# A change to a kernel

A Trainium2 kernel in raw Bass. Each change is traced through the code before it is run; then its result is given, and at the end why.

## The inputs

From the reference program:

~~~python
kernel_name = 'mk_vit_tower_cls_d1_tok_img256_r4_c111fc'
~~~

The reference program's inputs, by name, type and shape:

~~~text
x: float32 [128, 64, 64, 3]
cls_tok: float32 [1, 1, 64]
L0_tok_fc0_w: float32 [3, 32]
L0_tok_fc0_b: float32 [32]
L0_tok_ln0_g: float32 [32]
L0_tok_ln0_b: float32 [32]
L0_tok_w1r: float32 [4, 32, 32, 12, 12]
L0_tok_w1i: float32 [4, 32, 32, 12, 12]
L0_tok_w2r: float32 [4, 32, 32, 12, 12]
L0_tok_w2i: float32 [4, 32, 32, 12, 12]
L0_tok_conv_w: float32 [4, 32, 32]
L0_tok_conv_b: float32 [4, 32]
L0_tok_ln_g: float32 [4, 32]
L0_tok_ln_b: float32 [4, 32]
L0_tok_fc1_w: float32 [32, 128]
L0_tok_fc1_b: float32 [128]
L0_tok_fc2_w: float32 [128, 64]
L0_tok_fc2_b: float32 [64]
L0_tok_fc3_w: float32 [64, 1]
L0_tok_fc3_b: float32 [1]
L0_attn_W_xproj: float32 [64, 64]
L0_attn_W_xbproj: float32 [16, 64]
L0_attn_W_dt: float32 [64, 16]
L0_attn_b_dt: float32 [64]
L0_attn_A_log: float32 [64, 16]
L0_attn_D_skip: float32 [64]
L0_attn_W_out: float32 [64, 64]
L0_ffn_ln1_w: float32 [64]
L0_ffn_ln2_w: float32 [64]
L0_ffn_wq: float32 [64, 64]
L0_ffn_wk: float32 [32, 64]
L0_ffn_wv: float32 [32, 64]
L0_ffn_wo: float32 [64, 64]
L0_ffn_router_w: float32 [8, 64]
L0_ffn_w1: float32 [8, 170, 64]
L0_ffn_w2: float32 [8, 64, 170]
L0_ffn_w3: float32 [8, 170, 64]
~~~

## The kernel

This version passes the check below. Parts that the changes do not touch are left out, as marked.

~~~python
from contextlib import ExitStack
import concourse.bass as bass
import numpy as np
from concourse import mybir
F32 = mybir.dt.float32
ACT = mybir.ActivationFunctionType
ALU = mybir.AluOpType
AX = mybir.AxisListType
NI = 128
S = 64
C = 32
LAYERS = 4
# ... lines 13 to 16 left out
PX = 2048
CH = 512
# ... lines 19 to 36 left out
    ga = np.kron(np.eye(2), bx.T)
# ... lines 38 to 72 left out
def build_tokenizer(nc, io, place, h0, debug=None):
    pairs = NI // 2
    halves = pairs // 2
    with ExitStack() as ctx:
        def sb(name, shape):
            return ctx.enter_context(nc.sbuf_tensor("sb_" + name, shape, F32))
        def sem(name):
            return ctx.enter_context(nc.semaphore(name))
        table = sb("table", [128, max(p[2] for p in place.values())])
        def const(name):
            r, a, b = place[name]
            return table[0:r, a:b]
# ... lines 85 to 100 left out
        ones = sb("ones", [128, 128])
        gain = sb("gain", [128, 1])
# ... lines 103 to 108 stand in the diff
        fc3_bias = sb("fc3_bias", [128, 1])
        act_in = [sb(f"act_in{p}", [128, PX]) for p in range(2)]
        z_in = [sb(f"z_in{p}", [4 * B24, 2 * 8 * T26]) for p in range(2)]
        v_sb = sb("v_sb", [116, 1024])
        zeros = sb("zeros", [128, CH])
        square = [sb(f"square{p}", [128, 16 * (C + 1)]) for p in range(2)]
# ... lines 115 to 118 left out
        act_px = [sb(f"act_px{p}", [128, CH]) for p in range(2)]
        minus_half = sb("minus_half", [128, 16])
        unit = [sb(f"unit{p}", [128, CH]) for p in range(2)]
        act_out = [sb(f"act_out{p}", [128, PX]) for p in range(2)]
        pix = [sb(f"pix{p}", [128, PX]) for p in range(2)]
        f1_sb = sb("f1_sb", [128, 32 * T26])
# ... lines 125 to 132 stand in the diff
        w_mix = [sb(f"w_mix{p}", [128, NK * MODE]) for p in range(2)]
# ... lines 134 to 136 left out
        H = [ctx.enter_context(nc.psum_tensor(f"H{j}", [128, CH], F32)) for j in range(4)]
        TC = ctx.enter_context(nc.psum_tensor("TC", [128, CH], F32))
        TP = ctx.enter_context(nc.psum_tensor("TP", [128, CH], F32))
        M = [ctx.enter_context(nc.psum_tensor(f"M{j}", [128, CH], F32)) for j in range(2)]
        table_in = sem("table_in")
        param_in = sem("param_in")
        layer_in = sem("layer_in")
# ... lines 144 to 148 left out
        zl = [sem(f"z_loaded{p}") for p in range(2)]
        st_a = [sem(f"act_stored{p}") for p in range(2)]
        st_x = [sem(f"f2_stored{p}") for p in range(2)]
        st_h = [sem(f"head_stored{p}") for p in range(2)]
        a_done = sem("stepA_done")
        v_ready = sem("v_ready")
# ... lines 155 to 158 left out
        unit_ready = sem("unit_ready")
        tc_ready = sem("tc_ready")
        act_ready = sem("act_ready")
# ... lines 162 to 180 left out
        fc1_done = sem("fc1_done")
        fc1_act = sem("fc1_act")
# ... lines 183 to 197 stand in the diff
            if first:
                at_least(e, h_ready, 8 * P + 4 * p - 4)
                e.dma_start(image_in[p][:, :], images[n]).then_inc(ld[p], 16)
                return
            at_least(e, h_ready, 8 * P + 4 * p - 4)
            e.dma_start(act_in[p][:, :], act_d[n]).then_inc(ld[p], 16)
            for i in range(2):
                e.dma_start(z_in[p][:, :].rearrange("q (g i m) -> q i g m", g=8, i=2)[:, i],
# ... lines 206 to 213 stand in the diff
            e.wait_ge(f2_ready, 2 * P + p + 1)
# ... lines 215 to 221 stand in the diff
            return (g0 + j - lag, 1 - p, j - lag + 4) if back else None
        def pe_mid(e, P, p, front, back, first, layer):
            it = 2 * P + p
            g0 = 4 * it
            def inverse_x():
                e.wait_ge(ld[p] if first else zl[p], 16 * (P + 1) if first else 32 * (P - halves + 1))
                at_least(e, f1_ready, 2 * (it - 1))
                gb = const("gb").rearrange("q (h t n) -> q t h n", h=2, t=2)
# ... lines 230 to 240 left out
            def conv(j):
                if j == 0:
                    e.wait_ge(ld[p], 16 * (P + 1))
                    e.wait_ge(y_s, 48 * (layer + 1))
                at_least(e, unit_ready, g0 + j - 3)
                for u in range(4):
                    b = 4 * j + u
                    e.matmul(H[j][:, 128 * u:128 * u + 128], act_in[p][:, 128 * b:128 * b + 128],
                             conv_block[:, :], start=(u == 0), stop=False, skip_group_check=True)
            def inverse_y(j):
                if j == 0:
                    e.wait_ge(v_ready, 2 * it + 2)
                if first:
                    at_least(e, unit_ready, g0 + j - 3)
                    e.matmul(H[j][:, :], image_t[:, 128 * (j // 2):128 * (j // 2) + 128],
                             fc0_block[:, 512 * (j % 2):512 * (j % 2) + 512],
                             start=True, stop=True).then_inc(h_ready, 1)
                    return
                at = 64 * (j % 2)
                e.matmul(H[j][:, :], const("ga")[at:at + 52, :], v_sb[at:at + 52, CH * (j // 2):CH * (j // 2) + CH],
                         start=False, stop=True, skip_group_check=True).then_inc(h_ready, 1)
            def to_channels(c, q, k):
                e.wait_ge(px_ready, c + 1)
                at_least(e, act_ready, c)
                for u in range(4):
                    mm = e.transpose(TC[:, 128 * u:128 * u + 128], act_px[k % 2][:, 128 * u:128 * u + 128],
                                     const("ident"))
                mm.then_inc(tc_ready, 1)
# ... lines 269 to 306 left out
            def squares(j):
                e.wait_ge(h_ready, g0 + j + 1)
                at_least(e, var_ready, g0 + j - 1)
                e.activation(square[j % 2][:, :].rearrange("p (y c) -> p y c", c=C + 1)[:, :, 0:C],
                             H[j][:, :].rearrange("p (y c) -> p y c", c=C), ACT.Square,
                             scale=float(C) ** -0.5).then_inc(sq_ready, 1)
            def gelus(c, q, k):
                e.wait_ge(affine_ready, c + 1)
                at_least(e, tc_ready, c - 1)
                e.activation(act_px[k % 2][:, :], unit[k % 2][:, :], gelu).then_inc(px_ready, 1)
                if k == 0:
                    at_least(e, f1_done, 2 * (it - 1))
                dst = pix[q][:, :].rearrange("p (c x) -> p c x", c=16)[:, :, 32 * k:32 * k + 32]
                e.activation(dst, unit[k % 2][:, :].rearrange("p (x c) -> p c x", c=16), gelu).then_inc(pix_ready, 1)
            def channels_out(c, q, k):
                e.wait_ge(tc_ready, c + 1)
                if k == 0:
                    at_least(e, st_a[q], 16 * P)
                e.activation(act_out[q][:, 512 * k:512 * k + 512], TC[:, :], ACT.Copy).then_inc(act_ready, 1)
# ... lines 326 to 350 left out
        def dve_mid(e, P, p, front, back, first):
            it = 2 * P + p
            g0 = 4 * it
            def variance(j):
                e.wait_ge(sq_ready, g0 + j + 1)
                e.tensor_reduce(var[j][:, :], square[j % 2][:, :].rearrange("p (y c) -> p y c", c=C + 1), AX.X,
                                ALU.add).then_inc(var_ready, 1)
            def normal(c, k):
                rows = unit[k % 2][:, :].rearrange("p (y c) -> p y c", c=C)
                e.wait_ge(rstd_ready, c + 1)
                at_least(e, pix_ready, c - 1)
                e.tensor_tensor(rows, H[k][:, :].rearrange("p (y c) -> p y c", c=C),
                                rstd[k][:, :].unsqueeze(2).to_broadcast([128, 16, C]), ALU.mult).then_inc(unit_ready, 1)
                e.wait_ge(unit_ready, c + 1)
                e.tensor_tensor(rows, rows, gain_row[:, :].unsqueeze(1).to_broadcast([128, 16, C]),
                                ALU.mult).then_inc(scaled, 1)
                e.wait_ge(scaled, c + 1)
                e.tensor_tensor(rows, rows, shift_row[:, :].unsqueeze(1).to_broadcast([128, 16, C]),
                                ALU.add).then_inc(affine_ready, 1)
# ... lines 370 to 376 left out
            for j in range(4):
                if front and j == 2:
                    normal(g0, 0)
                if front and j % 2 == 0:
                    variance(j)
                    variance(j + 1)
                if front and j == 3:
# ... lines 384 to 569 stand in the diff
                return
# ... lines 571 to 591 stand in the diff
        def sp_mix_load(e, m, p, layer):
            q, ky = 2 * m + p, 2 * m + p
            if not (isinstance(m, int) and m == 0):
# ... lines 595 to 689 left out
        def dve_layer(e, n):
# ... lines 691 to 695 left out
            e.tensor_copy(conv_col[:, :], TP[:, 0:C]).then_inc(conv_set, 1)
            e.wait_ge(conv_set, 4 * n + 3)
            e.tensor_tensor(conv_block[:, :].rearrange("p (g o) -> p g o", g=4),
                            const("maskc").rearrange("p (g o) -> p g o", g=4),
                            conv_col[:, :].unsqueeze(1).to_broadcast([128, 4, C]), ALU.mult).then_inc(conv_set, 1)
        def pe_layer(e, n):
# ... lines 702 to 717 stand in the diff
            fori = e.Fori
            e.dma_start(table[:, :], io["tables"]).then_inc(table_in, 16)
            e.dma_start(fc0_rows[0:3, :], io["fc0_w"]).then_inc(param_in, 16)
            e.dma_start(fc0_rows[3:4, :], io["fc0_b"].unsqueeze(0)).then_inc(param_in, 16)
            e.wait_ge(set_up, 5)
            for g in range(4):
                e.dma_start(fc1_rep[32 * g:32 * g + 32, :], io["fc1_w"]).then_inc(param_in, 16)
# ... lines 725 to 762 left out
            def layer_body(layer, last):
# ... lines 764 to 770 left out
                one_pass(False, last, halves * (layer + 1))
            one_pass(True, False, 0)
            with fori(0, LAYERS - 1) as layer:
# ... lines 774 to 780 stand in the diff
            e.wait_ge(table_in, 16)
            e.wait_ge(set_up, 5)
            for bank in (*M, TP):
# ... lines 784 to 796 stand in the diff
                with fori(1, NY // 2 - 1) as m:
                    for p in range(2):
                        pe_mix(e, m, p, layer, True)
# ... lines 800 to 808 stand in the diff
        @block.scalar
        def _(e):
            fori = e.Fori
# ... lines 812 to 819 stand in the diff
                with fori(1, NY // 2) as m:
                    for p in range(2):
                        act_mix(e, m, p, layer)
# ... lines 823 to 829 stand in the diff
        @block.vector
        def _(e):
            fori = e.Fori
# ... lines 833 to 840 left out
            e.tensor_reduce(fc0_mean[:, :], fc0_rows[:, :], AX.X, ALU.add).then_inc(set_up, 1)
            e.wait_ge(set_up, 4)
            e.scalar_tensor_tensor(out=fc0_center[:, :], in0=fc0_mean[:, 0:1].to_broadcast([4, C]), scalar=-1.0 / C,
                                   in1=fc0_rows[:, :], op0=ALU.mult, op1=ALU.add).then_inc(set_up, 1)
            e.wait_ge(prep_pe, 1)
            e.tensor_copy(fc0_rep[:, :], TP[0:97, 0:C]).then_inc(set_up, 1)
            e.wait_ge(set_up, 6)
# ... lines 848 to 858 stand in the diff
                    if more:
                        dve_center(e, m + 1, 0, layer)
                    dve_mix(e, m, 1, layer)
                dve_center(e, 0, 0, layer)
                two_ky(0, True)
                with fori(1, NY // 2 - 1) as m:
# ... lines 865 to 872 stand in the diff
        @block.gpsimd
        def _(e):
# ... lines 875 to 886 stand in the diff
R = 16
NH, HD, NKV = 4, 16, 2
NE = 8
HID = 170
PARTS = 3
HP = -(-HID // PARTS)
Q = 4
GI = 2 * Q
TOK = Q * T
# ... lines 896 to 909 left out
    t["heads"] = np.tile(np.kron(np.eye(NH), np.ones((HD, 1))), (2, 1)) * HD ** -0.5
# ... lines 911 to 915 left out
    at, place, cols = 0, {}, []
# ... lines 917 to 961 left out
        rows = np.zeros((NE, PARTS * HP, D), np.float32)
        rows[:, :HID] = w
        rows = rows.reshape(NE, PARTS, HP, D)
# ... lines 965 to 975 left out
def build_block(nc, io, tplace, wplace, eplace, h0, out):
    groups = NI // GI
    with ExitStack() as ctx:
        def sb(name, shape):
            return ctx.enter_context(nc.sbuf_tensor("blk_" + name, shape, F32))
        def sem(name):
            return ctx.enter_context(nc.semaphore("b_" + name))
# ... lines 983 to 985 left out
        def const(name):
            r, a, b = tplace[name]
            return tables[0:r, a:b]
        def wt(name):
            r, a, b = wplace[name]
            return weights[0:r, a:b]
# ... lines 992 to 998 left out
        wk_rot = sb("wk_rot", [128, 128])
# ... lines 1000 to 1006 stand in the diff
        log = sb("log", [128, TOK])
# ... lines 1008 to 1024 left out
        h1 = sb("h1", [128, TOK])
# ... lines 1026 to 1034 left out
        v_sb = sb("v", [T, GI * D])
# ... lines 1036 to 1042 left out
        st = [sb(f"st{k}", [T, GI]) for k in range(6)]
        silu = [sb(f"silu{p}", [2 * HP, TOK]) for p in range(2)]
        hid = [[sb(f"hid{p}{k}", [2 * HP, TOK]) for k in range(PARTS)] for p in range(2)]
        acc = sb("acc", [T, GI * D])
        part = sb("part", [T, GI * D])
        res = sb("res", [128, TOK])
# ... lines 1049 to 1055 stand in the diff
            p_turned=GI, p_copied=GI, yv=1, y_norm=1, y_turned=1, y_copied=1, wo=1, x2=1, router=1, gate=21,
            gate_exp=1, up=PARTS * NE, silu=PARTS * NE, hidden=PARTS * NE, down=NE, gated=NE, summed=NE - 1, residual=1, res_turned=1,
            fin=1)
        sig = {name: sem(name) for name in PER}
        loaded = sem("weights_loaded")
        experts_in = sem("experts_loaded")
        rows_in = sem("rows_in")
        stored = sem("stored")
        prep = sem("prepared")
        prep_pe = sem("prepared_pe")
        prep_act = sem("prepared_act")
        def wait(e, name, g, c=None):
            e.wait_ge(sig[name], PER[name] * g + (PER[name] if c is None else c))
# ... lines 1069 to 1075 stand in the diff
        @block.sync
        def _(e):
# ... lines 1078 to 1092 stand in the diff
            store(groups - 2)
            store(groups - 1)
            e.wait_ge(stored, 16 * groups)
        SLOTS = PARTS * (NE + 1)
# ... lines 1097 to 1105 left out
        def _(e):
            e.wait_ge(loaded, 32)
            e.matmul(B[0][:, 0:128], wt("wxr"), wt("wdt"), start=True, stop=True)
# ... lines 1109 to 1115 stand in the diff
                wait(e, "square", g, SQUARED[k] + 1)
                e.matmul(B[2][:, 0:TOK], const("mean"), sqr[:, :], start=True, stop=True).then_inc(sig["variance"], 1)
            def experts_slot(g, n):
                x, k = n // PARTS, n % PARTS
                if x < NE:
# ... lines 1121 to 1125 left out
                    one, two = pair_of(n)
# ... lines 1127 to 1142 left out
                if n == SLOTS - 1:
                    wait(e, "gated", g)
                    for q in range(Q):
                        mm = e.matmul(B[7][0:T, 128 * q:128 * q + 128], res[:, T * q:T * q + T], const("ident"),
# ... lines 1147 to 1158 stand in the diff
                e.matmul(B[0][:, 0:TOK], w_delta[:, :], xn[:, :], start=True, stop=True)
                e.matmul(B[1][:, 0:TOK], w_delta_b[:, :], xf[:, :], start=True, stop=True)
                e.matmul(B[2][:, 0:TOK], wt("wx"), xn[:, :], start=True, stop=True).then_inc(sig["proj"], 1)
                wait(e, "bc", g)
                def spread(row, bank):
# ... lines 1164 to 1319 left out
        def _(e):
            e.wait_ge(prep_pe, 1)
            for k, w in enumerate((w_delta, w_delta_b, wq_rot, wk_rot)):
                e.tensor_copy(w[:, :], B[k][:, 0:128]).then_inc(prep, 1)
            e.tensor_scalar(wskip[:, :], wt("wout"), wt("d_skip"), None, ALU.mult).then_inc(prep, 1)
            e.wait_ge(prep_act, 1)
            e.tensor_scalar(neg_a[:, :], neg_a[:, :], -1.0, None, ALU.mult).then_inc(prep, 1)
            for row in range(3 * NS):
                cp = e.tensor_copy(select[:, 128 * row:128 * row + 128].rearrange("p (i d) -> p i d", i=2),
# ... lines 1329 to 1334 stand in the diff
                    e.tensor_tensor(cen[:, :], src[:, :], B[1][:, 0:TOK], ALU.subtract).then_inc(sig["cen"], 1)
                    src = cen
                if k == 2:
                    e.tensor_tensor(y1[:, :], rs[:, :], rs[:, :], ALU.mult).then_inc(sig["ratio"], 1)
                    wait(e, "ratio", g, 1)
                    e.tensor_tensor(y1[:, :], y1[:, :], B[2][:, 0:TOK], ALU.mult).then_inc(sig["ratio"], 1)
                    wait(e, "ratio", g, 2)
                    e.tensor_scalar(ve[:, :], y1[:, :], eps, None, ALU.add).then_inc(sig["var_eps"], 1)
                else:
                    wait(e, "variance", g, SQUARED[k] + 1)
                    e.tensor_scalar(ve[:, :], B[2][:, 0:TOK], eps, None, ALU.add).then_inc(sig["var_eps"], 1)
                wait(e, "guess", g, k + 1)
                e.tensor_tensor(y1[:, :], y0[:, :], y0[:, :], ALU.mult).then_inc(sig["newton"], 1)
                wait(e, "newton", g, 3 * k + 1)
                e.tensor_tensor(rs[:, :], y1[:, :], ve[:, :], ALU.mult).then_inc(sig["newton"], 1)
                wait(e, "newton", g, 3 * k + 2)
                e.tensor_scalar(y1[:, :], rs[:, :], -0.5, 1.5, ALU.mult, ALU.add).then_inc(sig["newton"], 1)
                wait(e, "newton", g, 3 * k + 3)
                e.tensor_tensor(rs[:, :], y1[:, :], y0[:, :], ALU.mult).then_inc(sig["scale"], 1)
# ... lines 1354 to 1374 left out
            def experts_slot(g, n):
# ... lines 1376 to 1378 left out
                if x < NE:
                    wait(e, "silu", g, n + 1)
                    e.tensor_tensor(hid[x % 2][k][:, :], silu[n % 2][:, :], B[pair_of(n)[1]][0:2 * HP, 0:TOK],
                                    ALU.mult).then_inc(sig["hidden"], 1)
                if n == SLOTS - 1:
                    gated(g, NE - 1)
                    wait(e, "res_turned", g)
                    if isinstance(g, int) and g > 0:
# ... lines 1387 to 1398 stand in the diff
                wait(e, "soft_mag", g)
                for k in range(2):
                    e.tensor_scalar(pos[k][:, :], B[k][:, 0:TOK], wt("b_dt"), 0.0, ALU.add, ALU.max)\
# ... lines 1402 to 1438 left out
                e.tensor_tensor(h1[:, :], h_in[:, :], B[2][:, 0:TOK], ALU.add).then_inc(sig["h1"], 1)
# ... lines 1440 to 1500 left out
                def step(ins):
                    count[0] += 1
                    ins.then_inc(sig["gate"], 1)
                    wait(e, "gate", g, count[0])
# ... lines 1505 to 1555 left out
    h0 = nc.dram_tensor("tokens", (NI, S, S), F32).ap()
# ... lines 1557 to 1581 left out
~~~

## The check

Each version is built for the chip and then run in the instruction-level simulator with its race detector on. The run must end, and the outputs must be finite and agree with the reference within bounds. A version can fail by a data race, a semaphore race, a deadlock, NaN or inf, wrong values, a read of memory that it has not written, or a refusal by the build. The simulator fills memory that was never written with NaN and refuses most reads of bytes that still belong to an earlier tile.

## Change 1, to the kernel above

~~~diff
--- before.py
+++ after.py
@@ -103,6 +103,8 @@
         shift = sb("shift", [128, 1])
         fc1_rep = sb("fc1_rep", [128, 128])
         fc1_bias = sb("fc1_bias", [128, 1])
+        fc1_scaled = sb("fc1_scaled", [128, 128])
+        fc1_shifted = sb("fc1_shifted", [128, 1])
         fc2_w = sb("fc2_w", [128, 64])
         fc2_bias = sb("fc2_bias", [128, 1])
         fc3_pad = sb("fc3_pad", [128, 32])
@@ -125,8 +127,7 @@
         f2_sb = [sb(f"f2_sb{p}", [112, 16 * T26]) for p in range(2)]
         dense1 = [sb(f"dense1_{p}", [128, CH]) for p in range(4)]
         dense2 = [sb(f"dense2_{p}", [128, CH]) for p in range(4)]
-        head_rows = sb("head_rows", [128, CH])
-        head = [sb(f"head{p}", [128, S]) for p in range(2)]
+        head_rows = [sb(f"head_rows{h}", [128, CH]) for h in range(2)]
         w_raw = [sb(f"w_raw{p}", [128, NK * C]) for p in range(2)]
         w_sum = [sb(f"w_sum{p}", [128, NK]) for p in range(2)]
         w_cen = [sb(f"w_cen{p}", [128, NK * C]) for p in range(2)]
@@ -183,15 +184,15 @@
         fc2_done = sem("fc2_done")
         fc2_act = sem("fc2_act")
         fc3_done = sem("fc3_done")
-        head_copied = sem("head_copied")
-        head_turned = sem("head_turned")
+        fold_pe = sem("fold_pe")
+        fold_set = sem("fold_set")
         head_ready = sem("head_ready")
         def at_least(eng, s, n):
             if not isinstance(n, int) or n > 0:
                 eng.wait_ge(s, n)
         images = io["x"].rearrange("(n i) h w c -> n (i h) (w c)", i=2)
         y_view = y_d.rearrange("(n i) q f -> n q i f", i=2)
-        heads = h0.rearrange("(n i) x y -> n (i x) y", i=2)
+        heads = h0.rearrange("n x y -> (n x y)").rearrange("(n h w v f) -> n h v w f", h=2, w=4, v=2, f=CH)
         x_view = x_d.rearrange("(n i) y m -> n i y m", i=2)
         GROUPS = [(0, 4), (4, 4), (8, 4), (12, 1)]
         def sp_load(e, P, p, n, first):
@@ -206,8 +207,10 @@
                             y_d[n * 2 + i].rearrange("q (g m) -> q g m", g=8)).then_inc(zl[p], 16)
         def sp_store(e, P, p, n, last):
             if last:
-                e.wait_ge(head_ready, 8 * (P - 4 * halves) + 4 * p + 4)
-                e.dma_start(heads[n], head[p][:, :]).then_inc(st_h[p], 16)
+                for half in range(2):
+                    e.wait_ge(head_ready, 2 * n + half + 1)
+                    for v in range(2):
+                        e.dma_start(heads[n][half, v], head_rows[half][v:128:32, :]).then_inc(st_h[half], 16)
                 return
             e.wait_ge(act_ready, 8 * P + 4 * p + 4)
             e.dma_start(act_d[n], act_out[p][:, :]).then_inc(st_a[p], 16)
@@ -215,7 +218,8 @@
             for i in range(2):
                 e.dma_start(x_d[n * 2 + i].rearrange("y (b m) -> (y b) m", b=4),
                             f2_sb[p][64 * i:64 * i + 48, :]).then_inc(st_x[p], 16)
-        HEAD0 = 4 * LAYERS * pairs
+        PAIRS0 = LAYERS * pairs
+        HEAD0 = 4 * PAIRS0
         def behind(g0, p, j, lag, front, back):
             if j >= lag:
                 return (g0 + j - lag, p, j - lag) if front else None
@@ -384,186 +388,203 @@
                     normal(g0 + 1, 1)
                 if back and j == 3:
                     spectrum()
-        def pe_last(e, P, p, front, back, layer):
+        FC1 = (M[0], M[1], TP, H[3])
+        def pe_last(e, P, p, front, back, back2, layer):
             it = 2 * P + p
             g0 = 4 * it
-            def bank(j):
-                return H[j % 2]
-            def inverse_x():
-                e.wait_ge(zl[p], 32 * (P - halves + 1))
+            local = it - PAIRS0
+            def inverse_x(u):
+                if u == 0:
+                    e.wait_ge(zl[p], 32 * (P - halves + 1))
+                    at_least(e, head_ready, 2 * local - 3)
+                else:
+                    e.wait_ge(v_ready, 2 * it + 1)
                 gb = const("gb").rearrange("q (h t n) -> q t h n", h=2, t=2)
-                for u in range(2):
-                    if back:
-                        e.wait_ge(fc1_act, 4 * (g0 - HEAD0 - 4) + 3 + u)
-                    for g in range(4):
-                        z = z_in[p][:, 52 * (4 * u + g):52 * (4 * u + g) + 52]
-                        for t in range(2):
-                            mm = e.matmul(M[u][64 * t:64 * t + 52, 128 * g:128 * g + 128], z, gb[:, t], start=True,
-                                          stop=True, skip_group_check=True)
-                    mm.then_inc(a_done, 1)
+                for g in range(4):
+                    z = z_in[p][:, 52 * (4 * u + g):52 * (4 * u + g) + 52]
+                    for t in range(2):
+                        mm = e.matmul(H[2][64 * t:64 * t + 52, 128 * g:128 * g + 128], z, gb[:, t], start=True,
+                                      stop=True, skip_group_check=True)
+                mm.then_inc(a_done, 1)
             def conv(j):
-                at_least(e, unit_ready, g0 + j - 1)
                 if j == 0:
                     e.wait_ge(ld[p], 16 * (P + 1))
                     e.wait_ge(y_s, 48 * (layer + 1))
+                at_least(e, unit_ready, g0 + j - 1)
                 for u in range(4):
                     b = 4 * j + u
-                    e.matmul(bank(j)[:, 128 * u:128 * u + 128], act_in[p][:, 128 * b:128 * b + 128],
+                    e.matmul(H[j % 2][:, 128 * u:128 * u + 128], act_in[p][:, 128 * b:128 * b + 128],
                              conv_block[:, :], start=(u == 0), stop=False, skip_group_check=True)
             def inverse_y(j):
                 if j == 0:
                     e.wait_ge(v_ready, 2 * it + 2)
                 at = 64 * (j % 2)
-                e.matmul(bank(j)[:, :], const("ga")[at:at + 52, :], v_sb[at:at + 52, CH * (j // 2):CH * (j // 2) + CH],
+                e.matmul(H[j % 2][:, :], const("ga")[at:at + 52, :], v_sb[at:at + 52, CH * (j // 2):CH * (j // 2) + CH],
                          start=False, stop=True, skip_group_check=True).then_inc(h_ready, 1)
-            def to_channels(c, q, k):
+            def to_channels(c, k):
                 e.wait_ge(unit_ready, c + 1)
                 at_least(e, act_ready, c)
                 for u in range(4):
                     mm = e.transpose(TC[:, 128 * u:128 * u + 128], unit[k % 2][:, 128 * u:128 * u + 128],
                                      const("ident"))
                 mm.then_inc(tc_ready, 1)
-            def dense1_of(w, c, q, k, j):
-                n = c - HEAD0
-                for v in range(2):
-                    at_least(e, fc1_act, 4 * n + 2 * w + v - 1)
-                    if w == 0 and v == 0:
-                        e.wait_ge(act_ready, c + 1)
-                        if j == 0 and front:
-                            e.wait_ge(v_ready, 2 * it + 2)
-                    at = 32 * (2 * w + v)
-                    e.matmul(M[v][:, :], fc1_rep[at:at + 32, :], act_out[q][at:at + 32, 512 * k:512 * k + 512],
+            def dense1_of(c, q, k):
+                e.wait_ge(act_ready, c + 1)
+                at_least(e, fc2_act, 2 * (c - HEAD0))
+                for r in range(4):
+                    e.matmul(FC1[r][:, :], fc1_scaled[32 * r:32 * r + 32, :],
+                             act_out[q][32 * r:32 * r + 32, 512 * k:512 * k + 512],
                              start=True, stop=True).then_inc(fc1_done, 1)
-            def dense2_of(w, c):
-                n = c - HEAD0
-                e.wait_ge(fc1_act, 4 * n + 2 * w + 2)
-                for v in range(2):
-                    mm = e.matmul((TP, H[3])[w][64 * v:64 * v + 64, :], fc2_w[:, :], dense1[2 * w + v][:, :],
-                                  start=True, stop=True, skip_group_check=True)
-                mm.then_inc(fc2_done, 1)
-            def dense3_of(c, q, k):
-                if k % 2 == 0:
-                    return
-                n = c - HEAD0
-                e.wait_ge(fc2_act, 2 * n + 2)
-                at_least(e, head_ready, n - 1)
+            def dense2_of(c):
+                for w in range(2):
+                    e.wait_ge(fc1_act, 4 * (c - HEAD0) + 2 * w + 2)
+                    for v in range(2):
+                        mm = e.matmul(FC1[w][64 * v:64 * v + 64, :], fc2_w[:, :], dense1[2 * w + v][:, :],
+                                      start=True, stop=True, skip_group_check=True)
+                    mm.then_inc(fc2_done, 1)
+            def dense3_of(c):
+                e.wait_ge(fc2_act, 2 * (c - HEAD0) + 2)
                 for w in range(4):
                     mm = e.matmul(H[2][32 * w:32 * w + 32, :], fc3_pad[:, :], dense2[w][:, :],
                                   start=True, stop=True, skip_group_check=True)
-                mm.then_inc(fc3_done, 2)
-            def turn_heads(c):
-                e.wait_ge(head_copied, c - HEAD0 + 1)
-                for u in range(4):
-                    mm = e.transpose(H[2][:, 128 * u:128 * u + 128], head_rows[:, 128 * u:128 * u + 128],
-                                     const("ident"))
-                mm.then_inc(head_turned, 2)
+                mm.then_inc(fc3_done, 1)
             if front:
-                inverse_x()
-            for j in range(4):
-                two, three, four = (behind(g0, p, j, lag, front, back) for lag in (2, 3, 4))
-                if front and j % 2 == 0:
-                    conv(j)
-                    conv(j + 1)
-                if four:
-                    dense2_of(1, four[0])
-                if three:
-                    dense1_of(0, *three, j)
-                if four:
-                    dense3_of(*four)
-                if front and j % 2 == 0:
-                    inverse_y(j)
-                    inverse_y(j + 1)
-                if three:
-                    dense1_of(1, *three, j)
-                if two:
-                    to_channels(*two)
-                if three:
-                    dense2_of(0, three[0])
-                if four and four[2] % 2:
-                    turn_heads(four[0])
-        def act_last(e, P, p, front, back):
+                inverse_x(0)
+            if back:
+                dense1_of(g0 - 4, 1 - p, 0)
+                to_channels(g0 - 3, 1)
+            if front:
+                inverse_x(1)
+            if back2:
+                if front:
+                    e.wait_ge(v_ready, 2 * it + 2)
+                else:
+                    e.wait_ge(head_ready, 2 * local - 3)
+                dense3_of(g0 - 5)
+            if back:
+                dense2_of(g0 - 4)
+            if front:
+                conv(0)
+            if back:
+                dense1_of(g0 - 3, 1 - p, 1)
+            if front:
+                conv(1)
+            if back:
+                to_channels(g0 - 2, 2)
+            if front:
+                inverse_y(0)
+                inverse_y(1)
+            if back:
+                dense2_of(g0 - 3)
+                to_channels(g0 - 1, 3)
+                dense1_of(g0 - 2, 1 - p, 2)
+                at_least(e, head_ready, 2 * local - 2)
+                dense3_of(g0 - 3)
+                dense2_of(g0 - 2)
+            if front:
+                conv(2)
+            if back:
+                dense1_of(g0 - 1, 1 - p, 3)
+            if front:
+                conv(3)
+                to_channels(g0, 0)
+                inverse_y(2)
+                inverse_y(3)
+            if back:
+                dense2_of(g0 - 1)
+            if not front:
+                e.wait_ge(head_ready, 2 * local - 1)
+                dense3_of(g0 - 1)
+        def act_last(e, P, p, front, back, back2):
             it = 2 * P + p
             g0 = 4 * it
+            def intermediate(u):
+                e.wait_ge(a_done, 2 * it + u + 1)
+                v = v_sb[:, :].rearrange("r (y g c) -> r g y c", g=8, c=4)[:, 4 * u:4 * u + 4]
+                e.activation(v, H[2][0:116, :].rearrange("r (g y c) -> r g y c", g=4, c=4),
+                             ACT.Copy).then_inc(v_ready, 1)
             def squares(j):
                 e.wait_ge(h_ready, g0 + j + 1)
                 at_least(e, var_ready, g0 + j - 1)
                 e.activation(square[j % 2][:, :].rearrange("p (y c) -> p y c", c=C + 1)[:, :, 0:C],
                              H[j % 2][:, :].rearrange("p (y c) -> p y c", c=C), ACT.Square,
                              scale=float(C) ** -0.5).then_inc(sq_ready, 1)
-            def gelus(c, q, k):
-                e.wait_ge(tc_ready, c + 1)
-                e.activation(act_out[q][:, 512 * k:512 * k + 512], TC[:, :], ACT.Identity, bias=shift[:, 0:1],
-                             scale=gain[:, 0:1]).then_inc(act_ready, 1)
-            def dense1_of(w, c):
-                n = c - HEAD0
-                for v in range(2):
-                    e.wait_ge(fc1_done, 4 * n + 2 * w + v + 1)
-                    e.activation(dense1[2 * w + v][:, :], M[v][:, :], ACT.Gelu, bias=fc1_bias[:, 0:1],
+            def dense1_of(c):
+                for r in range(4):
+                    e.wait_ge(fc1_done, 4 * (c - HEAD0) + r + 1)
+                    e.activation(dense1[r][:, :], FC1[r][:, :], ACT.Gelu, bias=fc1_shifted[:, 0:1],
                                  scale=1.0).then_inc(fc1_act, 1)
-            def dense2_of(w, c, k):
-                n = c - HEAD0
-                e.wait_ge(fc2_done, 2 * n + w + 1)
-                e.activation(dense2[2 * (k % 2) + w][:, :], (TP, H[3])[w][:, :], ACT.Gelu, bias=fc2_bias[:, 0:1],
-                             scale=1.0).then_inc(fc2_act, 1)
+            def dense2_of(c, k):
+                for w in range(2):
+                    e.wait_ge(fc2_done, 2 * (c - HEAD0) + w + 1)
+                    e.activation(dense2[2 * (k % 2) + w][:, :], FC1[w][:, :], ACT.Gelu, bias=fc2_bias[:, 0:1],
+                                 scale=1.0).then_inc(fc2_act, 1)
             if front:
-                for u in range(2):
-                    e.wait_ge(a_done, 2 * it + u + 1)
-                    v = v_sb[:, :].rearrange("r (y g c) -> r g y c", g=8, c=4)[:, 4 * u:4 * u + 4]
-                    e.activation(v, M[u][0:116, :].rearrange("r (g y c) -> r g y c", g=4, c=4),
-                                 ACT.Copy).then_inc(v_ready, 1)
-            for j in range(4):
-                two, three, four = (behind(g0, p, j, lag, front, back) for lag in (2, 3, 4))
-                if four:
-                    dense2_of(1, four[0], four[2])
-                if three:
-                    dense1_of(0, three[0])
-                if front:
-                    squares(j)
-                if three:
-                    dense1_of(1, three[0])
-                if two:
-                    gelus(*two)
-                if three:
-                    dense2_of(0, three[0], three[2])
-        def dve_last(e, P, p, front, back):
+                intermediate(0)
+            if back:
+                dense1_of(g0 - 4)
+            if front:
+                intermediate(1)
+            if back:
+                dense2_of(g0 - 4, 0)
+                dense1_of(g0 - 3)
+            if front:
+                squares(0)
+                squares(1)
+            if back:
+                dense2_of(g0 - 3, 1)
+                dense1_of(g0 - 2)
+                dense2_of(g0 - 2, 2)
+                dense1_of(g0 - 1)
+            if front:
+                squares(2)
+                squares(3)
+            if back:
+                dense2_of(g0 - 1, 3)
+        def dve_last(e, P, p, front, back, back2):
             it = 2 * P + p
             g0 = 4 * it
+            local = it - PAIRS0
             def variance(j):
                 e.wait_ge(sq_ready, g0 + j + 1)
                 e.tensor_reduce(var[j][:, :], square[j % 2][:, :].rearrange("p (y c) -> p y c", c=C + 1), AX.X,
                                 ALU.add).then_inc(var_ready, 1)
-            def normal(c, q, k):
+            def normal(c, k):
                 e.wait_ge(rstd_ready, c + 1)
                 at_least(e, tc_ready, c - 1)
                 e.tensor_tensor(unit[k % 2][:, :].rearrange("p (y c) -> p y c", c=C),
                                 H[k % 2][:, :].rearrange("p (y c) -> p y c", c=C),
                                 rstd[k][:, :].unsqueeze(2).to_broadcast([128, 16, C]), ALU.mult).then_inc(unit_ready, 1)
-            def copy_heads(c):
-                e.wait_ge(fc3_done, c - HEAD0 + 1)
-                e.tensor_copy(head_rows[:, :], H[2][:, :]).then_inc(head_copied, 2)
-            def heads_out(c, q, k):
-                e.wait_ge(head_turned, c - HEAD0 + 1)
-                if k == 1:
-                    at_least(e, st_h[q], 16 * ((P if p else P - 1) - LAYERS * halves))
-                for b in range(2):
-                    at = 16 * (k - 1 + b)
-                    out = e.tensor_scalar(
-                        head[q][:, at:at + 16].rearrange("p (u w v) -> p u w v", u=4, w=2),
-                        H[2][:, :].rearrange("p (u b w v) -> p u b w v", u=4, b=2, w=2)[:, :, b, :, 0:2],
-                        fc3_bias[:, 0:1], None, ALU.add)
-                out.then_inc(head_ready, 2)
-            for j in range(4):
-                one, four = (behind(g0, p, j, lag, front, back) for lag in (1, 4))
-                if four and four[2] % 2:
-                    copy_heads(four[0])
-                if one and j % 2 == 0:
-                    normal(*one)
-                if front:
-                    variance(j)
-                if one and j % 2:
-                    normal(*one)
-                if four and four[2] % 2:
-                    heads_out(*four)
+            def channels_out(c, q, k):
+                e.wait_ge(tc_ready, c + 1)
+                e.tensor_copy(act_out[q][:, 512 * k:512 * k + 512], TC[:, :]).then_inc(act_ready, 1)
+            def copy_heads(half, ago):
+                e.wait_ge(fc3_done, 2 * (local - ago) + half + 1)
+                at_least(e, st_h[half], 32 * (local - ago))
+                e.tensor_scalar(head_rows[half][:, :], H[2][:, :], fc3_bias[:, 0:1], None,
+                                ALU.add).then_inc(head_ready, 1)
+            if back:
+                channels_out(g0 - 3, 1 - p, 1)
+                normal(g0 - 2, 2)
+            if back2:
+                copy_heads(1, 2)
+            if back:
+                normal(g0 - 1, 3)
+                channels_out(g0 - 2, 1 - p, 2)
+            if front:
+                variance(0)
+                variance(1)
+            if back:
+                channels_out(g0 - 1, 1 - p, 3)
+                copy_heads(0, 1)
+            if front:
+                normal(g0, 0)
+                normal(g0 + 1, 1)
+                channels_out(g0, p, 0)
+                variance(2)
+                variance(3)
+            else:
+                copy_heads(1, 1)
         def pool_step(e, P, p, front):
             g0 = 8 * P + 4 * p
             if not front:
@@ -571,21 +592,6 @@
             for j in range(4):
                 e.wait_ge(var_ready, g0 + j + 1)
                 e.tensor_tensor(rstd[j][:, :], var[j][:, :], minus_half[:, :], ALU.pow).then_inc(rstd_ready, 1)
-        def pe_step(e, P, p, front, back, first, last, layer):
-            if last:
-                pe_last(e, P, p, front, back, layer)
-            else:
-                pe_mid(e, P, p, front, back, first, layer)
-        def act_step(e, P, p, front, back, first, last):
-            if last:
-                act_last(e, P, p, front, back)
-            else:
-                act_mid(e, P, p, front, back, first)
-        def dve_step(e, P, p, front, back, first, last):
-            if last:
-                dve_last(e, P, p, front, back)
-            else:
-                dve_mid(e, P, p, front, back, first)
         def since(eng, s, before, n):
             if not isinstance(n, int) or n > 0:
                 eng.wait_ge(s, before + n)
@@ -702,16 +708,24 @@
             e.wait_ge(conv_set, 4 * n + 2)
             e.matmul(TP[:, 0:C], conv_rep[:, :], const("center"), start=True, stop=True).then_inc(conv_pe, 1)
             e.wait_ge(conv_set, 4 * n + 4)
-        def whole_pass(fori, start, step, first, last):
-            peeled = 2 if first or last else 1
+        def whole_pass(fori, start, step, first):
+            peeled = 2 if first else 1
             for m in range(peeled):
-                step(start + m, 0, True, m > 0, first, last)
-                step(start + m, 1, True, True, first, last)
+                step(start + m, 0, True, m > 0, first)
+                step(start + m, 1, True, True, first)
             if halves > peeled:
                 with fori(peeled, halves) as m:
-                    step(start + m, 0, True, True, first, last)
-                    step(start + m, 1, True, True, first, last)
-            step(start + halves, 0, False, True, first, last)
+                    step(start + m, 0, True, True, first)
+                    step(start + m, 1, True, True, first)
+            step(start + halves, 0, False, True, first)
+        def last_pass(fori, step):
+            start = LAYERS * halves
+            step(start, 0, True, False, False)
+            step(start, 1, True, True, False)
+            with fori(1, halves) as m:
+                step(start + m, 0, True, True, True)
+                step(start + m, 1, True, True, True)
+            step(start + halves, 0, False, True, True)
         block = ctx.enter_context(nc.Block())
         @block.sync
         def _(e):
@@ -774,7 +788,7 @@
                 layer_body(layer, False)
             layer_body(LAYERS - 1, True)
             for p in range(2):
-                e.wait_ge(st_h[p], 16 * halves)
+                e.wait_ge(st_h[p], 32 * pairs)
         @block.tensor
         def _(e):
             fori = e.Fori
@@ -784,13 +798,18 @@
                 e.matmul(bank[:, :], zeros[:, 0:128], zeros[:, :], start=True, stop=True)
             e.matmul(TP[0:97, 0:C], const("rinp"), fc0_center[:, :], start=True, stop=True).then_inc(prep_pe, 1)
             e.wait_ge(set_up, 7)
-            whole_pass(fori, 0, lambda *at: pe_step(e, *at, None), True, False)
+            whole_pass(fori, 0, lambda *at: pe_mid(e, *at, None), True)
             def body(layer, last):
                 e.wait_ge(h_ready, 8 * halves * (layer + 1))
                 e.wait_ge(unit_ready, 8 * halves * (layer + 1))
                 e.wait_ge(act_ready, 8 * halves * (layer + 1))
                 e.wait_ge(f2_ready, 2 * halves * (layer + 1))
                 pe_layer(e, layer)
+                if last:
+                    e.wait_ge(param_in, 16 * 13)
+                    e.wait_ge(layer_in, 160 + 192 * LAYERS)
+                    e.matmul(TC[:, 0:1], fc1_rep[0:C, :], shift[0:C, 0:1], start=True, stop=True).then_inc(fold_pe, 1)
+                    e.wait_ge(fold_set, 2)
                 pe_combine(e, 0, 0, layer)
                 for p in range(2):
                     pe_mix(e, 0, p, layer, True)
@@ -800,9 +819,9 @@
                 for p in range(2):
                     pe_mix(e, NY // 2 - 1, p, layer, p == 0)
                 if last:
-                    e.wait_ge(param_in, 16 * 13)
-                whole_pass(fori, halves * (layer + 1),
-                           lambda *at: pe_step(e, *at, layer), False, last)
+                    last_pass(fori, lambda *at: pe_last(e, *at, layer))
+                else:
+                    whole_pass(fori, halves * (layer + 1), lambda *at: pe_mid(e, *at, layer), False)
             with fori(0, LAYERS - 1) as layer:
                 body(layer, False)
             body(LAYERS - 1, True)
@@ -812,8 +831,7 @@
             e.preload_act_table_set("gelu_and_others")
             e.wait_ge(layer_in, 160)
             e.wait_ge(set_up, 3)
-            step = lambda *at: act_step(e, *at)
-            whole_pass(fori, 0, step, True, False)
+            whole_pass(fori, 0, lambda *at: act_mid(e, *at), True)
             def body(layer, last):
                 for p in range(2):
                     act_mix(e, 0, p, layer)
@@ -823,7 +841,10 @@
                 e.wait_ge(layer_in, 160 + 192 * (layer + 1))
                 if last:
                     e.wait_ge(param_in, 16 * 13)
-                whole_pass(fori, halves * (layer + 1), step, False, last)
+                    e.wait_ge(fold_set, 2)
+                    last_pass(fori, lambda *at: act_last(e, *at))
+                else:
+                    whole_pass(fori, halves * (layer + 1), lambda *at: act_mid(e, *at), False)
             with fori(0, LAYERS - 1) as layer:
                 body(layer, False)
             body(LAYERS - 1, True)
@@ -848,11 +869,15 @@
             e.tensor_tensor(fc0_block[:, :].rearrange("p (y c) -> p y c", c=C),
                             const("maski").unsqueeze(2).to_broadcast([97, 32, C]),
                             fc0_rep[:, :].unsqueeze(1).to_broadcast([97, 32, C]), ALU.mult).then_inc(set_up, 1)
-            step = lambda *at: dve_step(e, *at)
             e.wait_ge(layer_in, 160)
-            whole_pass(fori, 0, step, True, False)
+            whole_pass(fori, 0, lambda *at: dve_mid(e, *at), True)
             def body(layer, last):
                 dve_layer(e, layer)
+                if last:
+                    e.wait_ge(param_in, 16 * 13)
+                    e.tensor_scalar(fc1_scaled[:, :], fc1_rep[:, :], gain[:, 0:1], None, ALU.mult).then_inc(fold_set, 1)
+                    e.wait_ge(fold_pe, 1)
+                    e.tensor_tensor(fc1_shifted[:, :], TC[:, 0:1], fc1_bias[:, :], ALU.add).then_inc(fold_set, 1)
                 def two_ky(m, more):
                     dve_center(e, m, 1, layer)
                     dve_mix(e, m, 0, layer)
@@ -865,8 +890,9 @@
                     two_ky(m, True)
                 two_ky(NY // 2 - 1, False)
                 if last:
-                    e.wait_ge(param_in, 16 * 13)
-                whole_pass(fori, halves * (layer + 1), step, False, last)
+                    last_pass(fori, lambda *at: dve_last(e, *at))
+                else:
+                    whole_pass(fori, halves * (layer + 1), lambda *at: dve_mid(e, *at), False)
             with fori(0, LAYERS - 1) as layer:
                 body(layer, False)
             body(LAYERS - 1, True)
@@ -875,12 +901,10 @@
             fori = e.Fori
             e.wait_ge(set_up, 7)
             step = lambda P, p, front, *at: pool_step(e, P, p, front)
-            whole_pass(fori, 0, step, True, False)
-            def body(layer, last):
-                whole_pass(fori, halves * (layer + 1), step, False, last)
+            whole_pass(fori, 0, step, True)
             with fori(0, LAYERS - 1) as layer:
-                body(layer, False)
-            body(LAYERS - 1, True)
+                whole_pass(fori, halves * (layer + 1), step, False)
+            last_pass(fori, step)
 T = S + 1
 D = S
 NS = 16
@@ -1000,7 +1024,6 @@
         wskip = sb("wskip", [128, 128])
         neg_a = sb("neg_a", [128, NS])
         select = sb("select", [128, 3 * NS * 128])
-        rows = sb("rows", [S, GI * D])
         h_in = sb("h_in", [128, TOK])
         cen = sb("cen", [128, TOK])
         sqr = sb("sqr", [128, TOK])
@@ -1049,7 +1072,7 @@
         fin = sb("fin", [T, GI * D])
         B = [ctx.enter_context(nc.psum_tensor(f"bank{j}", [128, 512], F32)) for j in range(8)]
         PER = dict(
-            rows_t=1, h_in=2, mean=2, cen=2, square=3, variance=3, ratio=2, var_eps=4, log=4, guess=4, newton=12, scale=4,
+            mean=2, cen=2, square=3, variance=3, ratio=2, var_eps=4, log=4, guess=4, newton=12, scale=4,
             normed=4, flipped=1, proj=1, soft_mag=2, soft_exp=2, soft_log=2, soft_pos=2, delta=2, du=2, bc=1,
             decay=NS, reset=1, bcast=NS, drive=NS, input=NS, scan=1, c_cast=NS, read=NS, added=NS - 1, scan_out=1, h1=1,
             qk=1, v=1, v_copied=1, rope=6, q_image=2, kx=Q, scores=GI, masked=GI, peak=2, shifted=2, expd=2, total=2, recip=1,
@@ -1069,7 +1092,7 @@
         SQUARED = (0, 1, None, 2)
         def by_token(ap):
             return ap.rearrange("p (q t) -> p q t", t=T)
-        h0_rows = h0.rearrange("(g m) x y -> g x m y", m=GI)
+        h0_rows = h0.rearrange("n x y -> (n x y)").rearrange("(g q a w u i x) -> g a u i w q x", q=Q, a=4, w=4, u=4, i=2, x=S)
         out_rows = out.rearrange("(g m) t d -> g t m d", m=GI)
         IMAGES = [(q, i) for q in range(Q) for i in range(2)]
         block = ctx.enter_context(nc.Block())
@@ -1078,15 +1101,21 @@
             e.dma_start(tables[:, :], io["block_tables"]).then_inc(loaded, 16)
             e.dma_start(weights[:, :], io["block_weights"]).then_inc(loaded, 16)
             def load(g):
-                e.dma_start(rows[:, :].rearrange("x (m y) -> x m y", m=GI), h0_rows[g]).then_inc(rows_in, 16)
+                for i in range(2):
+                    for a in range(4):
+                        for u in range(4):
+                            at = D * i + 16 * a + 4 * u
+                            e.dma_start(by_token(h_in[at:at + 4, :])[:, :, 1:T], h0_rows[g][a, u, i]).then_inc(rows_in, 16)
             def store(g):
-                wait(e, "fin", g)
+                if isinstance(g, int):
+                    wait(e, "fin", g)
                 e.dma_start(out_rows[g], fin[:, :].rearrange("t (m d) -> t m d", m=GI)).then_inc(stored, 16)
             load(0)
             e.dma_start(experts[:, :], io["expert_weights"]).then_inc(experts_in, 16)
-            wait(e, "rows_t", 0)
+            wait(e, "h1", 0)
             load(1)
             with e.Fori(1, groups - 1) as g:
+                wait(e, "h1", g)
                 store(g - 1)
                 e.wait_ge(stored, 16 * g)
                 load(g + 1)
@@ -1109,7 +1138,7 @@
             e.matmul(B[1][:, 0:128], wt("wxb"), wt("wdt"), start=True, stop=True)
             e.matmul(B[2][:, 0:128], wt("wq"), const("rot"), start=True, stop=True)
             e.matmul(B[3][:, 0:128], wt("wk"), const("rot"), start=True, stop=True).then_inc(prep_pe, 1)
-            e.wait_ge(prep, 7)
+            e.wait_ge(prep, 8)
             def norm(g, k, centred, src):
                 if centred:
                     e.matmul(B[1][:, 0:TOK], const("mean"), src[:, :], start=True, stop=True).then_inc(sig["mean"], 1)
@@ -1147,12 +1176,7 @@
                                       start=True, stop=True, skip_group_check=True)
                     mm.then_inc(sig["res_turned"], 1)
             def scan_phase(g, before):
-                e.wait_ge(rows_in, 16 * (g + 1))
-                for q in range(Q):
-                    mm = e.matmul(B[0][:, T * q + 1:T * q + T], rows[:, 128 * q:128 * q + 128],
-                                  const("ident")[0:S, 0:S], start=True, stop=True, skip_group_check=True)
-                mm.then_inc(sig["rows_t"], 1)
-                wait(e, "h_in", g)
+                e.wait_ge(rows_in, 512 * (g + 1))
                 norm(g, 0, True, h_in)
                 wait(e, "normed", g, 1)
                 wait(e, "flipped", g)
@@ -1329,6 +1353,8 @@
                                    const("ident").rearrange("p (i d) -> p i d", i=2)[:, :, row:row + 1]
                                    .to_broadcast([128, 2, D]))
             cp.then_inc(prep, 1)
+            e.tensor_copy(by_token(h_in[:, :])[:, :, 0:1], wt("cls").unsqueeze(1).to_broadcast([128, Q, 1]))\
+                .then_inc(prep, 1)
             def norm(g, k, src, dst, eps, weight):
                 if k < 2:
                     wait(e, "mean", g, k + 1)
@@ -1387,12 +1413,6 @@
                         e.wait_ge(stored, 16 * g)
                     e.tensor_tensor(fin[:, :], acc[:, :], B[7][0:T, :], ALU.add).then_inc(sig["fin"], 1)
             def scan_phase(g, before):
-                wait(e, "rows_t", g)
-                e.tensor_copy(by_token(h_in[:, :])[:, :, 1:T], by_token(B[0][:, 0:TOK])[:, :, 1:T])\
-                    .then_inc(sig["h_in"], 1)
-                e.tensor_copy(by_token(h_in[:, :])[:, :, 0:1], wt("cls").unsqueeze(1).to_broadcast([128, Q, 1]))\
-                    .then_inc(sig["h_in"], 1)
-                wait(e, "h_in", g)
                 norm(g, 0, h_in, xn, EPS, None)
                 wait(e, "normed", g, 1)
                 e.tensor_copy(by_token(xf[:, :]), by_token(xn[:, :])[:, :, ::-1]).then_inc(sig["flipped"], 1)
~~~

### Trace

1. Hunks in order.
- New `fc1_scaled`, `fc1_shifted`; `head_rows` becomes two buffers; `head` goes.
- Semaphores `fold_pe`, `fold_set` replace `head_copied`, `head_turned`.
- `heads` becomes a flat view; `sp_store` makes two stores per half on `st_h[half]`.
- `pe_last`, `act_last`, `dve_last` are rewritten: H[2] serves step A and fc3, FC1 = M[0], M[1], TP, H[3], H[0]/H[1] the conv, TC the transpose.
- Step helpers go; `last_pass` is added; the final wait is `32 * pairs`.
- A gain/shift fold runs before the last mix on PE and DVE.
- Block: `rows`, `rows_t`, `h_in` semaphores go; 32 DMAs per group fill `h_in`; `cls` is written once; `prep` becomes 8; `store` waits on `fin` only for an int.

2. Call shapes. `last_pass` gives P, p, front, back, back2, which is what the three functions take; `pool_step` gets its first three through the lambda. `whole_pass` gives five values, matching `pe_mid(e, *at, None)`. Local pairs 0 and 1 are peeled, the loop runs 2 to 63, the tail is 64.

3. Fold values. TC[:, 0:1] is fc1ᵀ·shift over 32 channels, plus `fc1_bias`; `fc1_scaled` multiplies row 32r+c by gain. This equals fc1 on gain·x+shift. PE waits `layer_in` 160+192·4 and `fold_set` 2; ACT waits `fold_set` 2. Does DVE read `gain` too early? It has only `param_in` printed, and `dve_layer`'s opening lines are left out. In middle layers DVE's `normal` uses `gain_row` with no other printed wait on `layer_in`, so a wait probably sits there, but that is not shown. TC's earlier ACT readers are closed by PE's `act_ready` wait of 8·halves·(layer+1).

4. H[2] by hand. `head_ready` after local pass L is 2L-1 for L from 1 to 63.
- L=0: `inverse_x(0)`, ACT copy, `inverse_x(1)` after `v_ready` 2it+1.
- L=1: `dense3_of(g0-3)` follows `inverse_y`, which waited 2it+2; `copy_heads(0,1)` makes `head_ready` 1.
- L=2: `inverse_x(0)` waits 1; `dense3_of(g0-5)` waits `v_ready` 2it+2; `copy_heads(1,2)` makes 2; PE waits 2L-2 = 2, then `dense3_of(g0-3)`; the copy makes 3.
- L=64: PE waits 125, which L=63 left, then 126, then 127; the last copy needs `fc3_done` 128, and 128 dense3 groups are issued.

The bank changes hands only through these waits. Rows 52 to 63 read by `H[2][0:116]` hold finite data from earlier matmuls, and `inverse_y` takes rows 0–51 and 64–115 only.

5. Does the order of the queues close a cycle? L=1, middle and L=64 were run.
- PE: `inverse_x(0)`, dense1(g0-4), to_channels(g0-3), `inverse_x(1)`, dense2(g0-4), conv(0) needing `unit_ready` g0-1.
- DVE: channels_out(g0-3) after that transpose, then normal(g0-2), normal(g0-1).
- PE: dense1(g0-3) needs `fc2_act` 2(c-HEAD0), given by ACT's dense2(g0-4).
- ACT: squares(0), squares(1) need PE's first `inverse_y` pair, issued before PE's dense2(g0-3).
- PE: to_channels(g0-1) needs channels_out(g0-2), which needs only to_channels(g0-2).
- DVE: channels_out(g0-1) and copy_heads(0,1) come before normal(g0); PE has issued both producers before conv(2), which needs normal(g0).
- to_channels(g0) precedes `inverse_y(2)`, and DVE puts channels_out(g0) before variance(2).

Every wait looks back, so no cycle exists among the compute engines.

6. Buffers reused in the tower.
- FC1: dense2 w=0 overwrites M[0] after `fc1_act` 4n+2, w=1 overwrites M[1] after 4n+4; the next dense1 waits both `fc2_act`.
- `dense1`: refilled after `fc1_done` of a matmul issued behind dense2 of the previous chunk. The Trainium skill's TensorE page states that MATMULs complete in program order, so that increment covers the reads.
- `dense2[0..1]`: chunk 2 is written after `fc2_done` from a matmul behind `dense3_of(g0-3)`; chunk 0 of the next pair is likewise behind `dense3_of(g0-5)`.
- `unit`: `tc_ready` c-1 covers the transpose of c-2. `act_out`: pair L-2's dense1 all precede to_channels of pair L. `rstd[2]`: the pool waits variance(2), which DVE issues after normal(g0-2).
- H[0], H[1]: conv waits `unit_ready` g0+j-1, the previous user's count.

7. Head stores. Store n, half waits 2n+half+1, matching step 4. The copy of pair n waits `st_h[half]` 32n, two DMAs of 16 per pair, so no later store can fill it; the total is 2048 = 32·64. Half 1 of pair n now comes in pass n+2, which needs pair n+2's load. Does sync issue that load first? The loop body is left out; `sp_load` waits only `h_ready` 4it-4, fit for a prefetch. This stays an unseen point, not a shown fault.

8. Layout. The flat tower order is n, half, w=(k%2, w'), v, f=(u, i, x), with y = 16k+4u+2w'+v, as the removed `heads_out` had. The block reads (g q a w u i x): a=(half, k%2), w=(w', v). Partition `D * i + 16 * a + 4 * u` plus w is 64i+y, token x+1. Both views hold 524288 elements. `head_rows[half][v:128:32, :]` steps dim 0, giving [4, 512] on both sides.

9. `h_in`. 32·16 = 512 per group, and PE waits 512(g+1). `load(g+1)` follows `h1` g, whose instruction is the last printed reader. DMAs touch columns 1:T; `cls` column 0 is written once and counted: 4+1+1+1+1 = 8. DVE's cen read follows `mean`, which PE sends after both waits.

10. Removed waits. `wait(e, "h_in", g)` also held PE's mean write to B[1] behind DVE's earlier work. The reads before the router in group g-1 are presumably covered by its `normed` wait; which bank the router uses is left out. In the loop, `store(g-1)` now relies on `h1` g coming after `fin` g-1. Both are DVE increments, and the skill's PSUM page calls VectorE's queue strict FIFO. `scan_phase(g, before)` suggests that the experts of g-1 are issued inside it, but the placement is not printed. Sync itself cannot lock here: `fin` g needs `store(g-1)`, while `h1` g comes before `fin` g.

11. Space. The tokenizer grows by about 2 KiB per partition and the block loses 2 KiB; the total cannot be formed.

12. Weighing. No printed line yields a fault. The riskiest new access is the H[2] sharing, closed by `at_least(e, head_ready, 2 * local - 3)` and the `v_ready` 2it+2 wait. What remains lies in left-out lines, among it the `layer_in` wait before `gain`, sync's load order, `fin` before `h1`, and B[1]'s last reader. A pass is expected, with a race or a hang as the residual risk.

Verdict before the run: it passes the check (chance of passing: 73 in 100).

### Result

The version passed the check. It also gave the right result on a Trainium2 chip.

## Why change 1 passed

A near version failed with a data race:

~~~text
RaceCondition: Single-core race (core 0)
WRITE(blk_fin) without proper synchronization with prior op READ(blk_fin) that updates b_stored to 16, but this WRITE only waited on b_stored >= 0. The prior op is SDMA packets on HWDGE queue of SP (qSPDynamicHW) engines 0,1,2,3,4,5,6,7,8,9,10,11,12 (#2139 on engine 0).
Prior Instruction I-6168 :  SP DMACopy out=[dt.float32@out_0_dram_set:R[SP_tmp_6166][[64, 65], [4160, 8], [1, 64]], R64[SP_bcreg1_lo:SP_bcreg1_hi]] in=[dt.float32@blk_fin_set:[[512, 65], [64, 8], [1, 64]], R64[SP_bcreg1_lo:SP_bcreg1_hi]] queue=qSPDynamicHW mode=Copy oob_is_err=True cce_op=AluOpType.bypass single_packet=False ant_dge_precooked=True  update:S[b_stored]+=16
[cut]
~~~

From that version to this one:

~~~diff
--- before.py
+++ after.py
@@ -1108,5 +1108,6 @@
                             e.dma_start(by_token(h_in[at:at + 4, :])[:, :, 1:T], h0_rows[g][a, u, i]).then_inc(rows_in, 16)
             def store(g):
-                wait(e, "fin", g)
+                if isinstance(g, int):
+                    wait(e, "fin", g)
                 e.dma_start(out_rows[g], fin[:, :].rearrange("t (m d) -> t m d", m=GI)).then_inc(stored, 16)
             load(0)
@@ -1115,6 +1116,7 @@
             load(1)
             with e.Fori(1, groups - 1) as g:
+                wait(e, "h1", g)
                 store(g - 1)
-                wait(e, "h1", g)
+                e.wait_ge(stored, 16 * g)
                 load(g + 1)
             store(groups - 2)
~~~

The near version broke at the reuse of `fin`. VectorE waits on `stored` itself only under `if isinstance(g, int) and g > 0:`, so in a `Fori` trip nothing next to the write of `fin` holds it behind the store that reads it.

Sync closes this with `e.wait_ge(stored, 16 * g)`, between `store(g - 1)` and `load(g + 1)`. PE starts group g+1 only after `e.wait_ge(rows_in, 512 * (g + 1))` evaluated for that group, so work fed by the new load follows the finished store. The rest of the chain, that `fin` g is written behind input of group g+1, is likely from `scan_phase(g, before)`; its placement is not printed.

The near version dropped that wait. Its message names a WRITE of `blk_fin` that "only waited on b_stored >= 0" against the store's READ, which takes `b_stored` to 16. That is the first store, issued in the loop with a register offset; the write is likely `fin` 1.

Two more lines differ: `if isinstance(g, int):` removes sync's own `fin` wait in the loop, and `wait(e, "h1", g)` moves ahead of the store. That wait stands in for the `fin` wait, likely because VectorE issues `fin` g-1 earlier, and the Trainium skill calls its queue strict FIFO. The deciding rule comes from the message and code: a buffer read by a DMA is rewritten by a compute engine only when that write is ordered behind the DMA's completion, here by a wait its completion meets.

The trace in hindsight. The forecast was right. Steps 4 to 6 decided it for the tower, and their counts hold on recount: `head_ready` 125, 126, 127 at the tail and `fc3_done` 128. The block side was closed only in part: step 10 says "`fin` g needs `store(g-1)`" but quotes neither VectorE's int-only condition nor sync's `e.wait_ge(stored, 16 * g)`, the line whose absence raced in the near version. Step 3 (the `layer_in` wait before `gain`), step 7 (sync's load order) and step 10 (`fin` before `h1`, the last reader of B[1]) rested on left-out lines. The pass settles that none of them fails in the simulated run.

To carry over. When a change reorders loads and stores on a queue inside a runtime loop, look for consumer waits that exist only for integer group numbers, and find the line on the issuing queue that replaces them in symbolic trips.
